# A change to a kernel

A Trainium2 kernel in raw Bass. Each change is traced through the code before it is run; then its result is given, and at the end why.

## The inputs

From the reference program:

~~~python
kernel_name = 'mk_early_fusion_d1_tok_img1024_r4_8daf4b'
~~~

The reference program's inputs, by name, type and shape:

~~~text
x: float32 [32, 3, 96, 96]
txt: float32 [32, 32, 256]
L0_tok_ln1_g: float32 [768]
L0_tok_ln1_b: float32 [768]
L0_tok_W_proj: float32 [768, 256]
L0_tok_b_proj: float32 [256]
L0_tok_ln2_g: float32 [256]
L0_tok_ln2_b: float32 [256]
L0_tok_cls_token: float32 [1, 1, 256]
L0_tok_pos_emb: float32 [1, 37, 256]
L0_attn_q_w: float32 [16, 64, 256]
L0_attn_q_b: float32 [16, 1, 64]
L0_attn_k_w: float32 [16, 64, 256]
L0_attn_k_b: float32 [16, 1, 64]
L0_attn_v_w: float32 [16, 64, 256]
L0_attn_v_b: float32 [16, 1, 64]
L0_attn_l_w: float32 [256, 1024]
L0_attn_l_b: float32 [1, 256]
L0_ffn_w_g: float32 [256, 8]
L0_ffn_c_fc: float32 [8, 256, 1024]
L0_ffn_c_proj: float32 [8, 1024, 256]
~~~

## The kernel

This version passes the check below. Parts that the changes do not touch are left out, as marked.

~~~python
from contextlib import ExitStack
import concourse.bass as bass
from concourse import mybir
F32 = mybir.dt.float32
F32R = mybir.dt.float32r
BF16 = mybir.dt.bfloat16
I32 = mybir.dt.int32
U32 = mybir.dt.uint32
ALU = mybir.AluOpType
ACT = mybir.ActivationFunctionType
AX = mybir.AxisListType.X
BATCH, SEQ, D = 32, 69, 256
NPATCH, NTXT, PD = 36, 32, 768
HEADS, HD = 16, 64
NEXP, FF, TOPK = 8, 1024, 2
# ... lines 16 to 18 left out
EPS = 1e-5
SCALE = HD ** -0.5
KD = D // 128
KP = PD // 128
# ... lines 23 to 30 stand in the diff
TPG = 3
TR = GT // TPG
TILES = GROUPS * TPG
NQKV = 3 * PAIRS
START = [*range(8), *range(16, 20), *range(8, 16), *range(20, NQKV)]
UNITS = 2 * BPG
UH = HEADS // 2
UP = UH // 2
ROW = D + 1 + NEXP
NSLOT = NEXP * CAP
XR = CAP // 6
XT = CAP // XR
HALVES = ((0, CAP // 2 + CAP // 2 % 2), (CAP // 2 + CAP // 2 % 2, CAP))
CHOICES = TOPK * NEXP
# ... lines 45 to 48 left out
def runs(first, count):
    found = []
    for b in range(BPG):
        n = 0
        while n < count:
            t, r = divmod(b * SEQ + first + n, TR)
            m = min(count - n, TR - r)
# ... lines 56 to 63 stand in the diff
        self.i, self.k, self.span = i, k, span
    def of(self, f):
        if self.k is None:
            return f(self.i)
        return self.k * (f(self.i + self.span) - f(self.i)) + f(self.i)
def sweep(eng, body, n, head, tail, span):
    for i in range(head):
        body(Step(i))
    with eng.Fori(0, (n - head - tail) // span) as k:
        for i in range(head, head + span):
            body(Step(i, k, span))
    for i in range(n - tail, n):
        body(Step(i))
def wait(eng, sem, step, f):
    assert step.k is None or f(step.i) >= 0
    if step.k is not None or f(step.i) > 0:
        eng.wait_ge(sem, step.of(f))
def wait_apart(eng, sem, step, f):
    wait(eng, sem, step, f)
    if step.k is not None:
        eng.nop(nofuse=True)
# ... lines 85 to 93 left out
def group_uses(g, u):
# ... lines 95 to 101 left out
    if g + 1 < GROUPS:
        if u == 0:
            uses += [("xt", g + 1, c) for c in range(KD)]
        uses += [("qkv", g + 1, c) for c in qkv_of(u)]
    return uses
# ... lines 107 to 113 stand in the diff
        def sb(name, shape, dt=F32, stack=ctx):
            return stack.enter_context(nc.sbuf_tensor(name, shape, dt))
        def sem(name):
            return ctx.enter_context(nc.semaphore(name))
        pair = [ctx.enter_context(nc.psum_tensor(f"pair{i}", [128, 2, 512], F32)) for i in range(2)]
        shared = [ctx.enter_context(nc.psum_tensor(f"shared{i}", [128, 512], F32)) for i in range(2)]
        vt_ps = ctx.enter_context(nc.psum_tensor("vt_ps", [128, 512], F32))
        ct_ps = ctx.enter_context(nc.psum_tensor("ct_ps", [128, 512], F32))
        ident = sb("ident", [128, 128])
        rows = sb("rows", [TR, TILES, D])
        ids = sb("ids", [TR, TILES, 1], I32)
        xg1 = sb("xg1", [XR, XT, ROW])
        pos_sb = sb("pos_sb", [TR, TPG, D])
# ... lines 127 to 132 stand in the diff
        place_of = sb("place_of", [XR, NEXP, XT])
        sent = sb("sent", [TR, TPG, ROW])
# ... lines 135 to 154 left out
        found = sb("found", [XR, NEXP, XT])
        found_ix = [sb(f"found_ix{i}", [XR, XT], I32) for i in range(2)]
        bmem = ctx.enter_context(ExitStack())
        wq_hi = sb("wq_hi", [128, KD, NQKV * 128], F32R, bmem)
        wq_lo = sb("wq_lo", [128, KD, NQKV * 128], F32R, bmem)
        wl_hi = sb("wl_hi", [128, PAIRS, D], F32R, bmem)
        wl_lo = sb("wl_lo", [128, PAIRS, D], F32R, bmem)
        qkv = [sb(f"qkv{i}", [128, NQKV, GT], F32, bmem) for i in range(2)]
        ctx_hi = sb("ctx_hi", [128, PAIRS, GT], F32R, bmem)
        ctx_lo = sb("ctx_lo", [128, PAIRS, GT], F32R, bmem)
        bq_sb = sb("bq_sb", [128, NQKV], F32, bmem)
# ... lines 166 to 184 stand in the diff
        flat1 = qkv[1][:, :, :].rearrange("p c n -> p (c n)")
        wq_raw = flat1[:, 0:KD * NQKV * 128].rearrange("p (k n) -> p k n", k=KD)
        wl_raw = flat0[:, 0:PAIRS * D].rearrange("p (k n) -> p k n", k=PAIRS)
# ... lines 188 to 196 stand in the diff
            xT_hi = sb("xT_hi", [128, KD, GT], F32R, smem)
            xT_lo = sb("xT_lo", [128, KD, GT], F32R, smem)
            expo = [sb(f"expo{i}", [SEQ, UH, SEQ], F32, smem) for i in range(2)]
            vals = [sb(f"vals{i}", [SEQ, UH, HD], F32, smem) for i in range(2)]
            top = sb("top", [SEQ, UH], F32, smem)
# ... lines 202 to 209 left out
            n_rs = sb("n_rs", [TR, TPG], F32, smem)
            m_stat = sb("m_stat", [TR, TPG, 6], F32, smem)
            m_mv = sb("m_mv", [TR, TPG, 2], F32, smem)
            m_rs = sb("m_rs", [TR, TPG], F32, smem)
        bmem.close()
        with ExitStack() as cmem:
# ... lines 216 to 223 left out
            act_f = [sb(f"act_f{i}", [128, CAP], F32, cmem) for i in range(2)]
            act_hi = sb("act_hi", [128, KF, CAP], F32R, cmem)
# ... lines 226 to 243 stand in the diff
        s_vt, s_score, s_top, s_sub, s_exp, s_zs, s_zi, s_val, s_ctx, s_c_hi, s_c_lo = (
            sem(n) for n in ("s_vt", "s_score", "s_top", "s_sub", "s_exp", "s_zs", "s_zi", "s_val", "s_ctx", "s_c_hi", "s_c_lo"))
        s_h2, s_h2_out, s_m_ln, s_x2 = (sem(n) for n in ("s_h2", "s_h2_out", "s_m_ln", "s_x2"))
        s_pick, s_place, s_found, s_found_ix, s_chosen, s_rank, s_gap, s_egap, s_prob, s_ids, s_fill, s_sent = (
            sem(n) for n in ("s_pick", "s_place", "s_found", "s_found_ix", "s_chosen", "s_rank", "s_gap", "s_egap",
                             "s_prob", "s_ids", "s_fill", "s_sent"))
        s_fcl, s_pjl, s_fc_hi, s_fc_lo, s_pj_hi, s_pj_lo = (
            sem(n) for n in ("s_fcl", "s_pjl", "s_fc_hi", "s_fc_lo", "s_pj_hi", "s_pj_lo"))
        s_xg = [sem(f"s_xg{i}") for i in range(2)]
        s_xe, s_xe_hi, s_xe_lo, s_mid, s_gelu, s_act_hi, s_act_lo, s_y, s_yrow, s_added = (
            sem(n) for n in ("s_xe", "s_xe_hi", "s_xe_lo", "s_mid", "s_gelu", "s_act_hi", "s_act_lo", "s_y", "s_yrow", "s_added"))
        y_banks = [shared[0], shared[1], pair[0][:, 0, :], pair[0][:, 1, :], shared[0], shared[1]]
        def use(kind, step, shift, c):
            bank = USE[(kind, step.i + shift, c)][0]
# ... lines 258 to 325 stand in the diff
                    for e in range(NEXP):
                        for k in range(TOPK):
                            sp.dma_start(slots[e, :, k, :, :], xg[1][:, :, :]).then_inc(s_fill, 16)
                g = st.of(lambda i: i)
                wait_apart(sp, s_h2, st, lambda i: i + 1)
                sp.dma_start(out_tile[:, bass.ds(g * TPG, TPG), :], h2[:, :, :]).then_inc(s_h2_out, 16)
# ... lines 332 to 342 left out
            def stage_d(st):
                if st.i + 1 < NEXP:
# ... lines 345 to 348 left out
                    load_pj(bass.ds(nxt, 1))
            sweep(sp, stage_d, NEXP, 1, 1, 2)
            sp.wait_ge(s_h2_out, 16 * GROUPS)
            sp.wait_ge(s_added, 16 * XT * NEXP)
# ... lines 353 to 358 stand in the diff
            pool.memset(xg[1][:, :, D:D + 1].bitcast(I32), FAR).then_inc(s_zeros, 1)
            pool.memset(ones[:, :], 1.0).then_inc(s_masks, 1)
            pool.memset(tri[:, :], 1.0).then_inc(s_masks, 1)
            pool.memset(minus1[:, :], -1.0).then_inc(s_masks, 1)
            pool.wait_ge(s_masks, 3)
            pool.affine_select(out=tri[:, :], in_=tri[:, :], compare_op=ALU.is_gt, fill=0.0, base=0,
                               pattern=[[1, TR]], channel_multiplier=-1).then_inc(s_masks, 1)
            pool.iota(carry[:, :], pattern=[[NSLOT, TOPK], [CAP, NEXP]], base=0, channel_multiplier=0,
                      allow_small_or_imprecise_dtypes=True).then_inc(s_masks, 1)
            pool.iota(expert[:, :, :], pattern=[[0, TPG], [1, NEXP]], base=0, channel_multiplier=0,
                      allow_small_or_imprecise_dtypes=True).then_inc(s_masks, 1)
            pool.iota(limit[:, :, :, :], pattern=[[0, TPG], [NSLOT, TOPK], [CAP, NEXP]], base=CAP, channel_multiplier=0,
                      allow_small_or_imprecise_dtypes=True).then_inc(s_masks, 1)
# ... lines 372 to 427 stand in the diff
            def weigh(st, shift):
                def before(n):
                    wait(pool, s_prob, st, lambda i: 6 * (i + shift) + n)
                wait(pool, s_pick, st, lambda i: PICKS * (i + shift + 1))
                pool.tensor_tensor(gap[:, :], best[:, 1, :], best[:, 0, :], ALU.subtract).then_inc(s_gap, 1)
# ... lines 433 to 457 left out
            def stage_b(st):
# ... lines 459 to 466 left out
                    weigh(st, -1)
                if st.i == 0:
# ... lines 469 to 475 stand in the diff
            weigh(Step(GROUPS), -1)
            send(Step(GROUPS), -1)
# ... lines 478 to 486 left out
            def stage_d(st):
# ... lines 488 to 493 left out
                for t in range(XT):
                    wait_apart(pool, s_yrow, st, lambda i: XT * i + t + 1)
                    pool.indirect_dma_start(out, bass.IndirectOffsetOnAxis(ap=xg[p][:, t, D:D + 1].bitcast(U32), axis=0),
                                            yrow[p][:, t, :], None, bounds_check=TOKENS - 1, oob_is_err=False,
                                            compute_op=ALU.add).then_inc(s_added, 16)
# ... lines 499 to 533 stand in the diff
                act.activation(qkv[(st.i + shift) % 2][:, c, :], shared[bank][:, 0:GT], ACT.Identity,
                               bias=bq_sb[:, c:c + 1]).then_inc(s_free[bank], 1)
# ... lines 536 to 550 left out
            def put_y(st, shift):
                for c in range(KD):
                    bank, nth = use("proj", st, shift, c)
                    wait(act, s_full[bank], st, nth)
                    act.activation(yT[:, c, :], shared[bank][:, 0:GT], ACT.Identity,
                                   bias=bl_sb[:, c:c + 1]).then_inc(s_free[bank], 1)
# ... lines 557 to 632 left out
                    put_xe(st, 1)
# ... lines 634 to 674 stand in the diff
                    return [rows[:, g * TPG + t, 0:D] for t in range(TPG)]
                return [rows[:, bass.ds(g * TPG + t, 1), 0:D].rearrange("p o d -> p (o d)") for t in range(TPG)]
# ... lines 677 to 688 left out
            def low_wl(h):
                dve.wait_ge(s_wl_hi, h + 1)
                w = slice(h * PAIRS // 2, (h + 1) * PAIRS // 2)
                dve.tensor_tensor(wl_lo[:, w, :], wl_raw[:, w, :], f32(wl_hi[:, w, :]), ALU.subtract).then_inc(s_wl_lo, 1)
            def norm_in_end(st, shift):
                src = rows_of(st, shift)
                wait(dve, s_n_rs, st, lambda i: i + shift + 1)
                for t in range(TPG):
# ... lines 697 to 735 stand in the diff
                    wait(dve, s_xT_hi, st, lambda i: KD * (i + shift) + c + 1)
                    dve.tensor_tensor(xT_lo[:, c, :], shared[bank][:, 0:GT], f32(xT_hi[:, c, :]), ALU.subtract)\
                        .then_inc(s_xT_lo, 1)
                    dve.wait_ge(s_xT_lo, st.of(lambda i: KD * (i + shift) + c + 1))
# ... lines 740 to 973 left out
        def _(pe):
            def three(dst, terms, first=True, last=True):
                for n, (l_hi, l_lo, r_hi, r_lo) in enumerate(terms):
                    pe.matmul(dst, l_hi, r_hi, start=(first and n == 0), stop=False)
# ... lines 978 to 1011 stand in the diff
                return bank
            def taken(st, kind, shift, blocks):
                for bank in range(2):
                    mine = [c for c in blocks if USE[(kind, st.i + shift, c)][0] == bank]
                    if mine:
                        wait(pe, s_free[bank], st, lambda i: USE[(kind, i + shift, mine[-1])][1])
            def ready(st, kind, nxt, shift):
                if use(kind, st, shift, KD - 1)[0] != use(nxt, st, shift, 0)[0]:
                    taken(st, kind, shift, [KD - 1])
            def turn_x(st, shift, blocks=range(KD)):
                wait(pe, s_xn, st, lambda i: i + shift + 1)
                for c in blocks:
                    bank = free(st, "xt", shift, c)
                    for t in range(TPG):
                        done = pe.transpose(shared[bank][:, t * TR:(t + 1) * TR], xn[:, t, c * 128:(c + 1) * 128],
# ... lines 1027 to 1071 left out
            def turn_y(st, shift):
                ready(st, "proj", "ytr", shift)
                for n, tiles in enumerate((range(1), range(1, TPG))):
                    bank = free(st, "ytr", shift, n)
                    for t in tiles:
                        for c in range(KD):
                            at = (t - tiles[0]) * D + c * 128
                            done = pe.transpose(shared[bank][0:TR, at:at + 128], yT[:, c, t * TR:(t + 1) * TR], ident[:, :])
                    done.then_inc(s_full[bank], 1)
            def turn_x2(st, shift):
                wait(pe, s_x2, st, lambda i: i + shift + 1)
                for c in range(KD):
                    bank = free(st, "x2t", shift, c)
                    for t in range(TPG):
                        done = pe.transpose(shared[bank][:, t * TR:(t + 1) * TR], sent[:, t, c * 128:(c + 1) * 128],
                                            ident[0:TR, 0:TR])
                    done.then_inc(s_full[bank], 1)
            def logit(st, shift):
                ready(st, "x2t", "logit", shift)
                bank = free(st, "logit", shift, 0)
                for t in range(TPG):
                    for c in range(KD):
                        done = pe.matmul(shared[bank][0:TR, t * NEXP:(t + 1) * NEXP], x2T[:, c, t * TR:(t + 1) * TR],
                                         wg_sb[:, c, :], start=(c == 0), stop=(c == KD - 1))
                done.then_inc(s_full[bank], 1)
            def count(st, shift):
                wait(pe, s_chosen, st, lambda i: i + shift + 1)
                bank = free(st, "rank", shift, 0)
                for t in range(TPG):
                    for b in range(t + 1):
                        pe.matmul(shared[bank][0:TR, t * CHOICES:(t + 1) * CHOICES], (tri[:, :] if b == t else ones[:, 0:TR]),
                                  chosen_b[:, b, :], start=(b == 0), stop=(b == t))
                for b in range(TPG):
                    done = pe.matmul(shared[bank][0:XR, TPG * CHOICES:(TPG + 1) * CHOICES], ones[:, :],
# ... lines 1106 to 1115 stand in the diff
                    score(Step(0), 0)
            pe.wait_ge(s_const, 48)
            pe.wait_ge(s_wl_lo, 2)
            pe.wait_ge(s_masks, 5)
# ... lines 1120 to 1211 left out
    w_qkv = np.concatenate([np.stack([q, k], 1).reshape(2 * PAIRS, 128, D), v]).transpose(2, 0, 1).reshape(D, NQKV * 128)
    q, k, v = blocks(L0_attn_q_b), blocks(L0_attn_k_b), blocks(L0_attn_v_b)
    b_qkv = np.concatenate([np.stack([q, k], 1).reshape(2 * PAIRS, 128), v.reshape(PAIRS, 128)]).T
    inputs = dict(
        patches=p, txt=txt, ln1_g=np.asarray(L0_tok_ln1_g).reshape(KP, 128).T,
        ln1_b=np.asarray(L0_tok_ln1_b).reshape(KP, 128).T, w_proj=L0_tok_W_proj,
        b_proj=np.asarray(L0_tok_b_proj).reshape(1, D), ln2_g=np.asarray(L0_tok_ln2_g).reshape(1, D),
        ln2_b=np.asarray(L0_tok_ln2_b).reshape(1, D), cls=np.asarray(L0_tok_cls_token).reshape(1, D),
        pos=np.asarray(L0_tok_pos_emb).reshape(NPATCH + 1, D), w_qkv=w_qkv, b_qkv=b_qkv,
        w_l=np.asarray(L0_attn_l_w).T, b_l=np.asarray(L0_attn_l_b).reshape(KD, 128).T, w_g=L0_ffn_w_g,
# ... lines 1222 to 1231 left out
~~~

## The check

Each version is built for the chip and then run in the instruction-level simulator with its race detector on. The run must end, and the outputs must be finite and agree with the reference within bounds. A version can fail by a data race, a semaphore race, a deadlock, NaN or inf, wrong values, a read of memory that it has not written, or a refusal by the build. The simulator fills memory that was never written with NaN and refuses most reads of bytes that still belong to an earlier tile. The race detector takes semaphore waits and drains, with what follows from them, as order. Queue order serves between TensorE's matmuls and transposes, except in the row-tile case below; on another engine it does not order a compute instruction's write after an earlier compute instruction's read, whatever the distance. It also counts as data races, when nothing orders them, two engines on one PSUM bank and 32-partition quadrant, reads included; two matmuls from different row tiles of one tiling mode into one bank and quadrant; and two Pool instructions in which different Q7 cores both read or both write the same 16 partitions, the cores being counted from each operand's start partition. A wait on an engine's compute instruction covers its earlier compute instructions. Most reads of SBUF or PSUM bytes last written under another tensor's name are refused, padding included.

## Change 1, to the kernel above

~~~diff
--- before.py
+++ after.py
@@ -23,8 +23,8 @@
 KF = FF // 128
 PAIRS = HEADS // 2
 PT = BATCH * NPATCH // 128
-PIECES = range(2, 8)
-PIECE = 3 * HEADS * HD // len(PIECES)
+PIECE = 3 * HEADS * HD // 6
+A_LN = 3
 BPG = 4
 GROUPS = BATCH // BPG
 GT = BPG * SEQ
@@ -56,8 +56,20 @@
             found.append((b, n, r, t, m))
             n += m
     return found
+def patch_runs(p):
+    found = []
+    for n in range(p * 128, (p + 1) * 128):
+        b, r = divmod(n, NPATCH)
+        t, row = divmod(b * SEQ + 1 + r, TR)
+        if found and found[-1][2] == t and found[-1][3] + found[-1][1] == row:
+            found[-1][1] += 1
+        else:
+            found.append([n - p * 128, 1, t, row])
+    return found
 POS_RUNS = runs(0, 1 + NPATCH)
-PATCH_RUNS = runs(1, NPATCH)
+PATCH_RUNS = [patch_runs(p) for p in range(PT)]
+def moved(p, last):
+    return 16 * sum(len(PATCH_RUNS[i]) for i in range(p, last + 1, 2))
 TEXT_RUNS = runs(1 + NPATCH, NTXT)
 class Step:
     def __init__(self, i, k=None, span=1):
@@ -107,7 +119,6 @@
 def program(nc, patches, txt, ln1_g, ln1_b, w_proj, b_proj, ln2_g, ln2_b, cls, pos,
             w_qkv, b_qkv, w_l, b_l, w_g, c_fc, c_proj, ident_in, out):
     USE = bank_uses()
-    z_dram = nc.dram_tensor("patch_rows", (PT * 128, D), F32, kind="Internal").ap()
     slots_dram = nc.dram_tensor("slot_rows", (TOPK * NSLOT, ROW), F32, kind="Internal").ap()
     ctx = ExitStack()
     with ctx:
@@ -127,6 +138,7 @@
         tri = sb("tri", [TR, TR], BF16)
         ones = sb("ones", [TR, XR], BF16)
         half = sb("half", [128, TPG])
+        root = sb("root", [128, 1])
         minus1 = sb("minus1", [128, TPG])
         expert = sb("expert", [TR, TPG, NEXP])
         limit = sb("limit", [XR, TPG, TOPK, NEXP])
@@ -166,19 +178,22 @@
         bl_sb = sb("bl_sb", [128, KD], F32, bmem)
         wg_sb = sb("wg_sb", [128, KD, NEXP], F32, bmem)
         z_stat = sb("z_stat", [128, 6], F32, bmem)
-        z_mv = sb("z_mv", [128, 2], F32, bmem)
-        z_rs = sb("z_rs", [128, 1], F32, bmem)
+        z_mv = [sb(f"z_mv{i}", [128, 2], F32, bmem) for i in range(2)]
+        z_rs = [sb(f"z_rs{i}", [128, 1], F32, bmem) for i in range(2)]
         z_row = [sb(f"z_row{i}", [128, D], F32, bmem) for i in range(2)]
         g2_sb = sb("g2_sb", [128, D], F32, bmem)
         b2_sb = sb("b2_sb", [128, D], F32, bmem)
-        zb_sb = sb("zb_sb", [128, D], F32, bmem)
+        bp_sb = sb("bp_sb", [2, D], F32, bmem)
         with ExitStack() as amem:
             pT_hi = [sb(f"pT_hi{i}", [128, KP, 128], F32R, amem) for i in range(2)]
             pT_lo = [sb(f"pT_lo{i}", [128, KP, 128], F32R, amem) for i in range(2)]
             a_stat = sb("a_stat", [128, 2, 6], F32, amem)
-            a_mv = sb("a_mv", [128, 2], F32, amem)
-            a_rs = sb("a_rs", [128, 1], F32, amem)
-            a_nb = sb("a_nb", [128, 1], F32, amem)
+            a_mv = [sb(f"a_mv{i}", [128, 2], F32, amem) for i in range(2)]
+            a_var = [sb(f"a_var{i}", [128, 1], F32, amem) for i in range(2)]
+            stat_row = [sb(f"stat_row{i}", [2, 128], F32, amem) for i in range(2)]
+            gain_bias = sb("gain_bias", [128, KP, 2], F32, amem)
+            sums = sb("sums", [2, D], F32, amem)
+            more_patches = sb("more_patches", [128, 2, PD], F32, amem)
             g1_sb = sb("g1_sb", [128, KP], F32, amem)
             b1_sb = sb("b1_sb", [128, KP], F32, amem)
         flat0 = qkv[0][:, :, :].rearrange("p c n -> p (c n)")
@@ -188,9 +203,8 @@
         at = PAIRS * D
         wp_raw = flat0[:, at:at + KP * D].rearrange("p (k n) -> p k n", k=KP)
         at += KP * D
-        patch = [flat0[:, at + i * PD:at + (i + 1) * PD] for i in range(2)]
+        patch = [flat0[:, at + i * PD:at + (i + 1) * PD] for i in range(2)] + [more_patches[:, i, :] for i in range(2)]
         at += 2 * PD
-        b1_wide = flat0[:, at:at + KP * 128].rearrange("p (k n) -> p k n", k=KP)
         wp_hi = ctx_hi[:, :, :].rearrange("p c n -> p (c n)")[:, 0:KP * D].rearrange("p (k n) -> p k n", k=KP)
         wp_lo = ctx_lo[:, :, :].rearrange("p c n -> p (c n)")[:, 0:KP * D].rearrange("p (k n) -> p k n", k=KP)
         with ExitStack() as smem:
@@ -226,18 +240,18 @@
             act_lo = sb("act_lo", [128, KF, CAP], F32R, cmem)
             xg = [sb("xg0", [XR, XT, ROW], F32, cmem), xg1]
             yrow = [sb(f"yrow{i}", [XR, XT, D], F32, cmem) for i in range(2)]
-        s_const, s_wp, s_gain, s_small, s_wll, s_pos, s_ident, s_class, s_text = (
-            sem(n) for n in ("s_const", "s_wp", "s_gain", "s_small", "s_wll", "s_pos", "s_ident", "s_class", "s_text"))
-        s_wql = [sem(f"s_wql{i}") for i in range(2)]
-        s_patch = [sem(f"s_patch{i}") for i in range(2)]
-        s_zdma = [sem(f"s_zdma{i}") for i in range(2)]
+        s_const, s_wp, s_gain, s_bp, s_small, s_wll, s_pos, s_ident, s_class, s_text = (
+            sem(n) for n in ("s_const", "s_wp", "s_gain", "s_bp", "s_small", "s_wll", "s_pos", "s_ident", "s_class", "s_text"))
+        s_wql = [sem(f"s_wql{i}") for i in range(6)]
+        s_patch = [sem(f"s_patch{i}") for i in range(4)]
         s_rows = [sem(f"s_rows{i}") for i in range(2)]
-        s_zeros, s_half, s_masks, s_a_rs, s_a_nb, s_z_rs, s_n_rs, s_m_rs = (
-            sem(n) for n in ("s_zeros", "s_half", "s_masks", "s_a_rs", "s_a_nb", "s_z_rs", "s_n_rs", "s_m_rs"))
-        s_a_ln, s_pn, s_pT, s_pT_hi, s_pT_lo, s_z, s_z1, s_z_ln, s_zn, s_zmul, s_zrow = (
-            sem(n) for n in ("s_a_ln", "s_pn", "s_pT", "s_pT_hi", "s_pT_lo", "s_z", "s_z1", "s_z_ln", "s_zn", "s_zmul", "s_zrow"))
-        s_wp_hi, s_wp_lo, s_wq_hi, s_wq_lo, s_wq_lo2, s_wl_hi, s_wl_lo, s_b1w, s_bw, s_zb = (
-            sem(n) for n in ("s_wp_hi", "s_wp_lo", "s_wq_hi", "s_wq_lo", "s_wq_lo2", "s_wl_hi", "s_wl_lo", "s_b1w", "s_bw", "s_zb"))
+        s_zeros, s_half, s_masks, s_n_rs, s_m_rs = (
+            sem(n) for n in ("s_zeros", "s_half", "s_masks", "s_n_rs", "s_m_rs"))
+        s_a_ln, s_a_std, s_z_rs, s_turned, s_stat, s_pT, s_pT_hi, s_pT_lo, s_z, s_z1, s_z_ln, s_zmul, s_zrow = (
+            sem(n) for n in ("s_a_ln", "s_a_std", "s_z_rs", "s_turned", "s_stat", "s_pT", "s_pT_hi", "s_pT_lo", "s_z", "s_z1", "s_z_ln",
+                             "s_zmul", "s_zrow"))
+        s_wp_hi, s_wp_lo, s_wq_hi, s_wq_lo, s_wq_lo2, s_wl_hi, s_wl_lo, s_gb, s_cs, s_sums = (
+            sem(n) for n in ("s_wp_hi", "s_wp_lo", "s_wq_hi", "s_wq_lo", "s_wq_lo2", "s_wl_hi", "s_wl_lo", "s_gb", "s_cs", "s_sums"))
         s_full = [sem(f"s_full{i}") for i in range(2)]
         s_free = [sem(f"s_free{i}") for i in range(2)]
         s_h, s_n_ln, s_xn, s_xT_hi, s_xT_lo = (sem(n) for n in ("s_h", "s_n_ln", "s_xn", "s_xT_hi", "s_xT_lo"))
@@ -258,68 +272,56 @@
             return bank, lambda i: USE[(kind, i + shift, c)][1]
         def f32(ap):
             return ap.bitcast(F32)
-        def piece(st, shift=0):
-            c = st.of(lambda i: (i + shift - 2) * PIECE)
-            return slice(c, c + PIECE) if st.k is None else bass.ds(c, PIECE)
         every = rows[:, :, :].rearrange("p (g t) d -> p t g d", t=TPG)
         block = ctx.enter_context(nc.Block())
         @block.sync
         def _(sp):
-            sp.dma_start(patch[0], patches[0]).then_inc(s_patch[0], 16)
+            def load_patch(i):
+                if i >= 4:
+                    sp.wait_ge(s_pT, i - 3)
+                    sp.wait_ge(s_a_ln, A_LN * (i - 4) + 1)
+                sp.dma_start(patch[i % 4], patches[i]).then_inc(s_patch[i % 4], 16)
+            def load_wq(n):
+                w = slice(n * PIECE, (n + 1) * PIECE)
+                sp.dma_start(wq_raw[:, :, w], w_qkv.rearrange("(k p) n -> p k n", p=128)[:, :, w]).then_inc(s_wql[n], 16)
+            def move_rows(i):
+                sp.wait_ge(s_zrow, i + 1)
+                for n, m, t, r in PATCH_RUNS[i]:
+                    sp.dma_start(rows[r:r + m, t, :], z_row[i % 2][n:n + m, :]).then_inc(s_rows[i % 2], 16)
+            sp.dma_start(ident[:, :], ident_in).then_inc(s_ident, 16)
+            load_patch(0)
+            sp.dma_start(wp_raw, w_proj.rearrange("(k p) n -> p k n", p=128)).then_inc(s_wp, 16)
             sp.dma_start(g1_sb[:, :], ln1_g).then_inc(s_gain, 16)
             sp.dma_start(b1_sb[:, :], ln1_b).then_inc(s_gain, 16)
-            sp.dma_start(wp_raw, w_proj.rearrange("(k p) n -> p k n", p=128)).then_inc(s_wp, 16)
-            sp.dma_start(ident[:, :], ident_in).then_inc(s_ident, 16)
-            sp.dma_start(patch[1], patches[1]).then_inc(s_patch[1], 16)
+            load_patch(1)
+            sp.wait_ge(s_bp, 1)
+            sp.dma_start(bp_sb[1:2, :], b_proj).then_inc(s_bp, 16)
             sp.dma_start(g2_sb[:, :], ln2_g.broadcast_to([128, D])).then_inc(s_small, 16)
             sp.dma_start(b2_sb[:, :], ln2_b.broadcast_to([128, D])).then_inc(s_small, 16)
-            sp.dma_start(zb_sb[:, :], b_proj.broadcast_to([128, D])).then_inc(s_small, 16)
-            sp.dma_start(bq_sb[:, :], b_qkv).then_inc(s_const, 16)
-            sp.dma_start(bl_sb[:, :], b_l).then_inc(s_const, 16)
-            sp.dma_start(wg_sb[:, :, :], w_g.rearrange("(k p) n -> p k n", p=128)).then_inc(s_const, 16)
+            load_patch(2)
+            load_wq(0)
+            load_patch(3)
+            for b in range(BPG):
+                t, r = divmod(b * SEQ, TR)
+                sp.dma_start(every[r:r + 1, t, :, :], cls.unsqueeze(1).broadcast_to([1, GROUPS, D])).then_inc(s_class, 16)
             txt_seq = txt.rearrange("(g b) s d -> b s g d", b=BPG)
-            def load_rows(st, shift):
-                g = st.of(lambda i: i + shift)
-                for n in range(2):
-                    wait_apart(sp, s_zdma[(st.i + shift + n) % 2], st, lambda i: 16 * ((i + shift + n) // 2 + 1))
-                if st.i + shift >= 2:
-                    wait_apart(sp, s_rows[(st.i + shift) % 2], st, lambda i: 16 * len(PATCH_RUNS) * ((i + shift) // 2))
-                for b, n, r, t, m in PATCH_RUNS:
-                    sp.dma_start(rows[r:r + m, bass.ds(g * TPG + t, 1), 0:D],
-                                 z_dram[bass.ds((g * BPG + b) * NPATCH + n, m), :].rearrange("(m o) d -> m o d", o=1))\
-                      .then_inc(s_rows[(st.i + shift) % 2], 16)
-            def stage_a(st):
-                if st.i + 1 in PIECES:
-                    wait_apart(sp, s_wq_hi, st, lambda i: i - 2)
-                    w = piece(st, 1)
-                    sp.dma_start(wq_raw[:, :, w], w_qkv.rearrange("(k p) n -> p k n", p=128)[:, :, w])\
-                      .then_inc(s_wql[(st.i + 1) % 2], 16)
-                if st.i + 2 < PT:
-                    wait_apart(sp, s_pT, st, lambda i: i + 1)
-                    j = st.of(lambda i: i + 2)
-                    sp.dma_start(patch[st.i % 2], patches[bass.ds(j, 1), :, :].rearrange("o p n -> (o p) n"))\
-                      .then_inc(s_patch[st.i % 2], 16)
-                if st.i == 0:
-                    sp.dma_start(wl_raw, w_l.rearrange("(k p) n -> p k n", p=128)).then_inc(s_wll, 16)
-                if st.i == 1:
-                    for b in range(BPG):
-                        t, r = divmod(b * SEQ, TR)
-                        sp.dma_start(every[r:r + 1, t, :, :], cls.unsqueeze(1).broadcast_to([1, GROUPS, D]))\
-                          .then_inc(s_class, 16)
-                if st.i == 2:
+            for i in range(4, PT):
+                load_wq(i - 3)
+                load_patch(i)
+                move_rows(i - 4)
+                if i == 4:
+                    sp.dma_start(bq_sb[:, :], b_qkv).then_inc(s_const, 16)
+                    sp.dma_start(bl_sb[:, :], b_l).then_inc(s_const, 16)
+                    sp.dma_start(wg_sb[:, :, :], w_g.rearrange("(k p) n -> p k n", p=128)).then_inc(s_const, 16)
+                if i == 5:
                     for b, n, r, t, m in TEXT_RUNS:
                         sp.dma_start(every[r:r + m, t, :, :], txt_seq[b, n:n + m, :, :]).then_inc(s_text, 16)
-                if PT - 2 <= st.i <= PT:
-                    load_rows(Step(st.i), 2 - PT)
-                if st.i >= 2:
-                    j = st.of(lambda i: i - 2)
-                    wait_apart(sp, s_zrow, st, lambda i: i - 1)
-                    sp.dma_start(z_dram[bass.ds(j * 128, 128), :], z_row[st.i % 2][:, :]).then_inc(s_zdma[st.i % 2], 16)
-            sweep(sp, stage_a, PT + 2, 3, 4, 2)
+                if i == 6:
+                    sp.dma_start(wl_raw, w_l.rearrange("(k p) n -> p k n", p=128)).then_inc(s_wll, 16)
+            for i in range(PT - 4, PT):
+                move_rows(i)
             out_tile = out.rearrange("(t p) d -> p t d", p=TR)
             def stage_b(st):
-                if st.i + 3 < GROUPS:
-                    load_rows(st, 3)
                 if st.i == 0:
                     sp.wait_ge(s_zeros, 3)
                     slots = slots_dram.rearrange("(k e t p) n -> e p k t n", k=TOPK, e=NEXP, p=XR)
@@ -353,6 +355,8 @@
         @block.gpsimd
         def _(pool):
             pool.memset(half[:, :], -0.5).then_inc(s_half, 1)
+            pool.memset(root[:, :], 0.5).then_inc(s_half, 1)
+            pool.memset(bp_sb[:, :], 0.0).then_inc(s_bp, 1)
             pool.memset(pos_sb[:, :, :], 0.0).then_inc(s_zeros, 1)
             pool.memset(xg[1][:, :, :], 0.0).then_inc(s_zeros, 1)
             pool.wait_ge(s_zeros, 2)
@@ -372,56 +376,60 @@
             pool.iota(place_of[:, :, :], pattern=[[CAP, NEXP], [XR, XT]], base=0, channel_multiplier=1,
                       allow_small_or_imprecise_dtypes=True).then_inc(s_masks, 1)
             pool.iota(ids[:, :, :], pattern=[[TR, TILES], [0, 1]], base=0, channel_multiplier=1).then_inc(s_masks, 1)
-            def root(rs, st, ready, f, done):
+            def root_of(rs, st, ready, f, done):
                 wait(pool, ready, st, f)
                 pool.tensor_tensor(rs, rs, half[0:rs.shape[0], 0:rs.shape[1]], ALU.pow).then_inc(done, 1)
             def add_positions(st, shift):
                 g = st.of(lambda i: i + shift)
-                wait(pool, s_rows[(st.i + shift) % 2], st, lambda i: 16 * len(PATCH_RUNS) * ((i + shift) // 2 + 1))
                 r = rows[:, g * TPG:(g + 1) * TPG, 0:D] if st.k is None else rows[:, bass.ds(g * TPG, TPG), 0:D]
                 pool.tensor_tensor(r, r, pos_sb[:, :, :], ALU.add).then_inc(s_h, 1)
-            def root_patches(st, shift):
-                root(a_rs[:, :], st, s_a_ln, lambda i: 3 * (i + shift + 1), s_a_rs)
-                pool.tensor_tensor(a_nb[:, :], a_mv[:, 0:1], minus1[:, 0:1], ALU.mult).then_inc(s_a_nb, 1)
-                wait(pool, s_a_nb, st, lambda i: 2 * (i + shift) + 1)
-                wait(pool, s_a_rs, st, lambda i: i + shift + 1)
-                pool.tensor_tensor(a_nb[:, :], a_nb[:, :], a_rs[:, :], ALU.mult).then_inc(s_a_nb, 1)
+            def root_patches(i):
+                pool.wait_ge(s_a_ln, A_LN * (i + 1))
+                pool.tensor_tensor(a_mv[i % 2][:, 1:2], a_var[i % 2][:, :], root[:, :], ALU.pow).then_inc(s_a_std, 1)
+            def root_rows(i):
+                pool.wait_ge(s_z_ln, 3 * (i + 1))
+                pool.tensor_tensor(z_rs[i % 2][:, :], z_rs[i % 2][:, :], half[:, 0:1], ALU.pow).then_inc(s_z_rs, 1)
+            def shift_rows(i):
+                z = z_row[i % 2][:, :]
+                pool.wait_ge(s_zmul, i + 1)
+                pool.tensor_tensor(z, z, b2_sb[:, :], ALU.add).then_inc(s_zrow, 1)
+            def low_wq(n):
+                w = slice(n * PIECE, (n + 1) * PIECE)
+                pool.wait_ge(s_wq_hi, n + 1)
+                pool.tensor_tensor(wq_lo[:, 0, w], wq_raw[:, 0, w], f32(wq_hi[:, 0, w]), ALU.subtract).then_inc(s_wq_lo, 1)
+            def rows_here(last):
+                for p in range(2):
+                    pool.wait_ge(s_rows[p], moved(p, last))
             def root_in(st, shift):
-                root(n_rs[:, :], st, s_n_ln, lambda i: 3 * (i + shift + 1), s_n_rs)
-            def stage_a(st):
-                if st.i == PT - 1:
+                root_of(n_rs[:, :], st, s_n_ln, lambda i: 3 * (i + shift + 1), s_n_rs)
+            pool.wait_ge(s_half, 2)
+            pool.wait_ge(s_masks, 3)
+            for _, n, r, t, m in POS_RUNS:
+                pool.dma_start(pos_sb[r:r + m, t, :], pos[n:n + m, :]).then_inc(s_pos, 16)
+            root_patches(0)
+            root_patches(1)
+            pool.wait_ge(s_small, 32)
+            for i in range(PT + 1):
+                if i < PT:
+                    root_rows(i)
+                if i + 2 < PT:
+                    root_patches(i + 2)
+                if i < PT:
+                    shift_rows(i)
+                if i < 6:
+                    low_wq(i)
+                if i == 7:
                     pool.wait_ge(s_pos, 16 * len(POS_RUNS))
                     pool.wait_ge(s_class, 16 * BPG)
                     pool.wait_ge(s_text, 16 * len(TEXT_RUNS))
+                    rows_here(1)
                     add_positions(Step(0), 0)
-                if st.i == PT:
+                if i == PT:
                     root_in(Step(0), 0)
-                if st.i + 1 < PT:
-                    root_patches(st, 1)
-                if st.i >= 2:
-                    p = st.i % 2
-                    wait(pool, s_zn, st, lambda i: i - 1)
-                    pool.tensor_tensor(z_row[p][:, :], z_row[p][:, :], g2_sb[:, :], ALU.mult).then_inc(s_zmul, 1)
-                    wait(pool, s_zmul, st, lambda i: i - 1)
-                    pool.tensor_tensor(z_row[p][:, :], z_row[p][:, :], b2_sb[:, :], ALU.add).then_inc(s_zrow, 1)
-                if 1 <= st.i <= PT:
-                    root(z_rs[:, :], st, s_z_ln, lambda i: 3 * i, s_z_rs)
-                if st.i in PIECES:
-                    w = piece(st)
-                    wait(pool, s_wq_hi, st, lambda i: i - 1)
-                    pool.tensor_tensor(wq_lo[:, 0, w], wq_raw[:, 0, w], f32(wq_hi[:, 0, w]), ALU.subtract)\
-                        .then_inc(s_wq_lo, 1)
-            pool.wait_ge(s_half, 1)
-            pool.wait_ge(s_masks, 3)
-            root_patches(Step(0), 0)
-            for _, n, r, t, m in POS_RUNS:
-                pool.dma_start(pos_sb[r:r + m, t, :], pos[n:n + m, :]).then_inc(s_pos, 16)
-            pool.wait_ge(s_small, 48)
-            sweep(pool, stage_a, PT + 2, 3, 4, 2)
             def root_mid(st, shift):
                 if st.i + shift >= 1:
                     wait_apart(pool, s_sent, st, lambda i: 16 * TOPK * TPG * (i + shift))
-                root(m_rs[:, :], st, s_m_ln, lambda i: 3 * (i + shift + 1), s_m_rs)
+                root_of(m_rs[:, :], st, s_m_ln, lambda i: 3 * (i + shift + 1), s_m_rs)
                 g = st.of(lambda i: i + shift)
                 t = slice(g * TPG, (g + 1) * TPG) if st.k is None else bass.ds(g * TPG, TPG)
                 pool.tensor_copy(sent[:, :, D:D + 1].bitcast(I32), ids[:, t, :]).then_inc(s_ids, 1)
@@ -469,7 +477,9 @@
                     pool.wait_ge(s_masks, 9)
                 if st.i == 1:
                     pool.wait_ge(s_fill, 16 * TOPK * NEXP)
+            rows_here(2)
             add_positions(Step(0), 1)
+            rows_here(PT - 1)
             sweep(pool, stage_b, GROUPS, 2, 2, 2)
             send(Step(GROUPS), -2)
             root_mid(Step(GROUPS), -1)
@@ -499,35 +509,44 @@
             sweep(pool, stage_d, NEXP, 1, 1, 2)
         @block.scalar
         def _(act):
-            def norm_patches_end(st, shift):
-                p = (st.i + shift) % 2
-                wait(act, s_a_nb, st, lambda i: 2 * (i + shift + 1))
-                act.activation(patch[p], patch[p], ACT.Identity, scale=a_rs[:, 0:1], bias=a_nb[:, 0:1]).then_inc(s_pn, 1)
-            norm_patches_end(Step(0), 0)
+            def high_patches(i):
+                act.wait_ge(s_pT, i + 1)
+                if i >= 2:
+                    act.wait_ge(s_z, i - 1)
+                for h in range(2):
+                    act.activation(pT_hi[i % 2][:, 3 * h:3 * h + 3, :],
+                                   pair[i % 2][:, h, 0:384].rearrange("p (k n) -> p k n", k=3), ACT.Copy).then_inc(s_pT_hi, 1)
+            def put_stats(i):
+                act.wait_ge(s_turned, i + 1)
+                if i >= 2:
+                    act.wait_ge(s_z, i - 1)
+                act.activation(stat_row[i % 2][:, :], vt_ps[0:2, i % 2 * 128:(i % 2 + 1) * 128], ACT.Copy).then_inc(s_stat, 1)
+            def scale_rows(i):
+                z = z_row[i % 2][:, :]
+                act.wait_ge(s_z1, i + 1)
+                act.wait_ge(s_z_rs, i + 1)
+                act.activation(z, z, ACT.Copy, scale=z_rs[i % 2][:, 0:1]).then_inc(s_zmul, 1)
+            def high_wq(n):
+                w = slice(n * PIECE, (n + 1) * PIECE)
+                act.wait_ge(s_wql[n], 16)
+                act.activation(wq_hi[:, :, w], wq_raw[:, :, w], ACT.Copy).then_inc(s_wq_hi, 1)
+            high_patches(0)
             act.wait_ge(s_gain, 32)
             act.wait_ge(s_wp, 16)
             for k in range(KP):
                 act.activation(wp_hi[:, k, :], wp_raw[:, k, :], ACT.Copy, scale=g1_sb[:, k:k + 1]).then_inc(s_wp_hi, 1)
-            def stage_a(st):
-                if st.i < PT:
-                    p = st.i % 2
-                    wait(act, s_pT, st, lambda i: i + 1)
-                    wait(act, s_z, st, lambda i: i - 1)
-                    for h in range(2):
-                        act.activation(pT_hi[p][:, 3 * h:3 * h + 3, :],
-                                       pair[p][:, h, 0:384].rearrange("p (k n) -> p k n", k=3), ACT.Copy)\
-                            .then_inc(s_pT_hi, 1)
-                if st.i in PIECES:
-                    w = piece(st)
-                    wait(act, s_wql[st.i % 2], st, lambda i: 16 * (i // 2))
-                    act.activation(wq_hi[:, :, w], wq_raw[:, :, w], ACT.Copy).then_inc(s_wq_hi, 1)
-                if st.i + 1 < PT:
-                    norm_patches_end(st, 1)
-                if st.i in (PT - 1, PT):
+            put_stats(0)
+            for i in range(PT):
+                if i + 1 < PT:
+                    high_patches(i + 1)
+                    put_stats(i + 1)
+                scale_rows(i)
+                if i < 6:
+                    high_wq(i)
+                if i >= PT - 2:
                     act.wait_ge(s_wll, 16)
-                    w = slice((st.i - PT + 1) * 4, (st.i - PT + 2) * 4)
+                    w = slice((i - PT + 2) * 4, (i - PT + 3) * 4)
                     act.activation(wl_hi[:, w, :], wl_raw[:, w, :], ACT.Copy).then_inc(s_wl_hi, 1)
-            sweep(act, stage_a, PT + 2, 3, 4, 2)
             def put_qkv(st, shift, c):
                 bank, nth = use("qkv", st, shift, c)
                 wait(act, s_full[bank], st, nth)
@@ -634,41 +653,40 @@
             sweep(act, stage_d, NEXP, 1, 1, 2)
         @block.vector
         def _(dve):
-            def norm_patches(st, shift):
-                p = (st.i + shift) % 2
-                wait(dve, s_patch[p], st, lambda i: 16 * ((i + shift) // 2 + 1))
-                x = patch[p]
+            def norm_patches(i):
+                dve.wait_ge(s_patch[i % 4], 16 * (i // 4 + 1))
+                x = patch[i % 4]
                 for h in range(2):
                     stats = dve.bn_stats(a_stat[:, h, :], x[:, h * 384:(h + 1) * 384])
                 stats.then_inc(s_a_ln, 1)
-                wait(dve, s_pn, st, lambda i: i + shift)
-                wait_apart(dve, s_a_ln, st, lambda i: 3 * (i + shift) + 1)
-                dve.bn_aggr(a_mv[:, :], a_stat[:, :, :].rearrange("p a b -> p (a b)")).then_inc(s_a_ln, 1)
-                wait(dve, s_a_ln, st, lambda i: 3 * (i + shift) + 2)
-                dve.tensor_scalar(a_rs[:, :], a_mv[:, 1:2], EPS, None, ALU.add).then_inc(s_a_ln, 1)
-            def low_patches(st):
-                p = st.i % 2
+                if i >= 2:
+                    dve.wait_ge(s_turned, i - 1)
+                dve.wait_ge(s_a_ln, A_LN * i + 1)
+                dve.bn_aggr(a_mv[i % 2][:, :], a_stat[:, :, :].rearrange("p a b -> p (a b)")).then_inc(s_a_ln, 1)
+                dve.wait_ge(s_a_ln, A_LN * i + 2)
+                dve.tensor_scalar(a_var[i % 2][:, :], a_mv[i % 2][:, 1:2], EPS, None, ALU.add).then_inc(s_a_ln, 1)
+            def low_patches(i):
                 for h in range(2):
-                    wait(dve, s_pT_hi, st, lambda i: 2 * i + h + 1)
-                    dve.tensor_tensor(pT_lo[p][:, 3 * h:3 * h + 3, :],
-                                      pair[p][:, h, 0:384].rearrange("p (k n) -> p k n", k=3),
-                                      f32(pT_hi[p][:, 3 * h:3 * h + 3, :]), ALU.subtract).then_inc(s_pT_lo, 1)
-            def norm_z(st):
-                p = (st.i - 1) % 2
+                    dve.wait_ge(s_pT_hi, 2 * i + h + 1)
+                    dve.tensor_tensor(pT_lo[i % 2][:, 3 * h:3 * h + 3, :],
+                                      pair[i % 2][:, h, 0:384].rearrange("p (k n) -> p k n", k=3),
+                                      f32(pT_hi[i % 2][:, 3 * h:3 * h + 3, :]), ALU.subtract).then_inc(s_pT_lo, 1)
+            def norm_z(i):
+                p = i % 2
                 z = z_row[p][:, :]
-                wait(dve, s_z, st, lambda i: i)
-                wait(dve, s_zdma[p], st, lambda i: 16 * ((i - 1) // 2))
-                dve.tensor_tensor(z, shared[p][:, 0:D], zb_sb[:, :], ALU.add).then_inc(s_z1, 1)
-                wait(dve, s_z1, st, lambda i: i)
-                dve.bn_stats(z_stat[:, :], z).then_inc(s_z_ln, 1)
-                wait_apart(dve, s_z_ln, st, lambda i: 3 * (i - 1) + 1)
-                dve.bn_aggr(z_mv[:, :], z_stat[:, :]).then_inc(s_z_ln, 1)
-                wait(dve, s_z_ln, st, lambda i: 3 * (i - 1) + 2)
-                dve.tensor_scalar(z_rs[:, :], z_mv[:, 1:2], EPS, None, ALU.add).then_inc(s_z_ln, 1)
-            def norm_z_end(st):
-                z = z_row[st.i % 2][:, :]
-                wait(dve, s_z_rs, st, lambda i: i - 1)
-                dve.tensor_scalar(z, z, z_mv[:, 0:1], z_rs[:, 0:1], ALU.subtract, ALU.mult).then_inc(s_zn, 1)
+                raw = shared[p][:, 0:D]
+                dve.wait_ge(s_z, i + 1)
+                dve.bn_stats(z_stat[:, :], raw).then_inc(s_z_ln, 1)
+                dve.wait_ge(s_z_ln, 3 * i + 1)
+                dve.bn_aggr(z_mv[p][:, :], z_stat[:, :]).then_inc(s_z_ln, 1)
+                dve.wait_ge(s_z_ln, 3 * i + 2)
+                if i >= 2:
+                    dve.wait_ge(s_zmul, i - 1)
+                dve.scalar_tensor_tensor(z_rs[p][:, :], a_var[p][:, :], EPS, z_mv[p][:, 1:2], ALU.mult, ALU.add).then_inc(s_z_ln, 1)
+                dve.wait_ge(s_small, 32)
+                if i >= 2:
+                    dve.wait_ge(s_rows[p], moved(p, i - 2))
+                dve.scalar_tensor_tensor(z, raw, z_mv[p][:, 0:1], g2_sb[:, :], ALU.subtract, ALU.mult).then_inc(s_z1, 1)
             def rows_of(st, shift):
                 g = st.of(lambda i: i + shift)
                 if st.k is None:
@@ -697,39 +715,36 @@
                     done = dve.tensor_scalar(xn[:, t, :], src[t], n_mv[:, t, 0:1], n_rs[:, t:t + 1],
                                              ALU.subtract, ALU.mult)
                 done.then_inc(s_xn, 1)
-            norm_patches(Step(0), 0)
+            norm_patches(0)
+            low_patches(0)
             dve.wait_ge(s_gain, 32)
-            dve.tensor_copy(b1_wide, b1_sb[:, :].unsqueeze(2).broadcast_to([128, KP, 128])).then_inc(s_b1w, 1)
+            dve.tensor_scalar(gain_bias[:, :, 0], g1_sb[:, :], -1.0, None, ALU.mult).then_inc(s_gb, 1)
+            dve.tensor_copy(gain_bias[:, :, 1], b1_sb[:, :]).then_inc(s_gb, 1)
             for k in range(KP):
                 dve.wait_ge(s_wp_hi, k + 1)
                 dve.scalar_tensor_tensor(wp_lo[:, k, :], wp_raw[:, k, :], g1_sb[:, k:k + 1], f32(wp_hi[:, k, :]),
                                          ALU.mult, ALU.subtract).then_inc(s_wp_lo, 1)
-            def stage_a(st):
-                if st.i + 1 < PT:
-                    norm_patches(st, 1)
-                if st.i >= 2:
-                    norm_z_end(st)
-                if st.i < PT:
-                    low_patches(st)
-                if st.i == 1:
-                    dve.wait_ge(s_bw, 1)
-                    dve.wait_ge(s_small, 48)
-                    dve.tensor_tensor(zb_sb[:, :], zb_sb[:, :], vt_ps[:, 0:D], ALU.add).then_inc(s_zb, 1)
-                    dve.wait_ge(s_zb, 1)
-                if 1 <= st.i <= PT:
-                    norm_z(st)
-                if st.i == PT - 1:
+            norm_patches(1)
+            for i in range(PT + 1):
+                if i + 1 < PT:
+                    low_patches(i + 1)
+                if i == 0:
+                    dve.wait_ge(s_cs, 1)
+                    dve.wait_ge(s_bp, 17)
+                    dve.tensor_tensor(sums[:, :], ct_ps[0:2, 0:D], bp_sb[:, :], ALU.add).then_inc(s_sums, 1)
+                if i < PT:
+                    norm_z(i)
+                if i + 2 < PT:
+                    norm_patches(i + 2)
+                if 1 <= i <= 6:
+                    w = slice((i - 1) * PIECE, i * PIECE)
+                    dve.wait_ge(s_wq_hi, i)
+                    dve.tensor_tensor(wq_lo[:, 1, w], wq_raw[:, 1, w], f32(wq_hi[:, 1, w]), ALU.subtract).then_inc(s_wq_lo2, 1)
+                if i == PT - 1:
                     norm_in(Step(0), 0)
-                if st.i == PT:
+                if i == PT:
                     norm_in_end(Step(0), 0)
-                if st.i in PIECES:
-                    w = piece(st)
-                    wait(dve, s_wq_hi, st, lambda i: i - 1)
-                    dve.tensor_tensor(wq_lo[:, 1, w], wq_raw[:, 1, w], f32(wq_hi[:, 1, w]), ALU.subtract)\
-                        .then_inc(s_wq_lo2, 1)
-                if st.i == PT:
                     low_wl(0)
-            sweep(dve, stage_a, PT + 2, 3, 4, 2)
             def low_xT(st, shift):
                 for c in range(KD):
                     bank, nth = use("xt", st, shift, c)
@@ -978,34 +993,47 @@
                     pe.matmul(dst, l_hi, r_lo, start=False, stop=False)
                     done = pe.matmul(dst, l_lo, r_hi, start=False, stop=(last and n == len(terms) - 1))
                 return done
-            def turn_patches(st, shift):
-                p = (st.i + shift) % 2
-                wait(pe, s_pn, st, lambda i: i + shift + 1)
-                wait(pe, s_pT_lo, st, lambda i: 2 * (i + shift - 1))
+            def turn_patches(i):
+                pe.wait_ge(s_patch[i % 4], 16 * (i // 4 + 1))
+                if i >= 2:
+                    pe.wait_ge(s_pT_lo, 2 * (i - 1))
                 for k in range(KP):
-                    done = pe.transpose(pair[p][:, k // 3, k % 3 * 128:(k % 3 + 1) * 128],
-                                        patch[p][:, k * 128:(k + 1) * 128], ident[:, :])
+                    done = pe.transpose(pair[i % 2][:, k // 3, k % 3 * 128:(k % 3 + 1) * 128],
+                                        patch[i % 4][:, k * 128:(k + 1) * 128], ident[:, :])
                 done.then_inc(s_pT, 1)
-            def project(st):
-                p = st.i % 2
-                wait(pe, s_pT_lo, st, lambda i: 2 * (i + 1))
-                wait(pe, s_z1, st, lambda i: i - 1)
+            def turn_stats(i):
+                pe.wait_ge(s_a_std, i + 1)
+                if i >= 2:
+                    pe.wait_ge(s_stat, i - 1)
+                pe.transpose(vt_ps[0:2, i % 2 * 128:(i % 2 + 1) * 128], a_mv[i % 2][:, :], ident[:, :]).then_inc(s_turned, 1)
+            def project(i):
+                p = i % 2
+                pe.wait_ge(s_pT_lo, 2 * (i + 1))
+                if i >= 2:
+                    pe.wait_ge(s_z1, i - 1)
                 three(shared[p][:, 0:D], [(pT_hi[p][:, k, :], pT_lo[p][:, k, :], wp_hi[:, k, :], wp_lo[:, k, :])
-                                          for k in range(KP)]).then_inc(s_z, 1)
+                                          for k in range(KP)], last=False)
+                if i == 0:
+                    pe.wait_ge(s_sums, 1)
+                pe.wait_ge(s_stat, i + 1)
+                pe.matmul(shared[p][:, 0:D], stat_row[p][:, :], sums[:, :], start=False, stop=True).then_inc(s_z, 1)
             pe.wait_ge(s_ident, 16)
-            turn_patches(Step(0), 0)
-            pe.wait_ge(s_b1w, 1)
+            turn_patches(0)
+            turn_patches(1)
+            turn_stats(0)
+            pe.wait_ge(s_gb, 2)
             pe.wait_ge(s_wp, 16)
             for k in range(KP):
-                done = pe.matmul(vt_ps[:, 0:D], b1_wide[:, k, :], wp_raw[:, k, :], start=(k == 0), stop=(k == KP - 1))
-            done.then_inc(s_bw, 1)
+                done = pe.matmul(ct_ps[0:2, 0:D], gain_bias[:, k, :], wp_raw[:, k, :], start=(k == 0), stop=(k == KP - 1))
+            done.then_inc(s_cs, 1)
             pe.wait_ge(s_wp_lo, KP)
-            def stage_a(st):
-                if st.i + 1 < PT:
-                    turn_patches(st, 1)
-                if st.i < PT:
-                    project(st)
-            sweep(pe, stage_a, PT + 2, 3, 4, 2)
+            project(0)
+            turn_stats(1)
+            for i in range(1, PT):
+                if i + 1 < PT:
+                    turn_patches(i + 1)
+                    turn_stats(i + 1)
+                project(i)
             def free(st, kind, shift, c):
                 bank, nth = use(kind, st, shift, c)
                 wait(pe, s_free[bank], st, lambda i: nth(i) - 1)
@@ -1106,10 +1134,9 @@
                                      chosen_b[:, b, :], start=(b == 0), stop=(b == TPG - 1))
                 done.then_inc(s_full[bank], 1)
             pe.wait_ge(s_z1, PT)
-            pe.wait_ge(s_zb, 1)
             turn_x(Step(0), 0)
-            pe.wait_ge(s_wq_lo, len(PIECES))
-            pe.wait_ge(s_wq_lo2, len(PIECES))
+            pe.wait_ge(s_wq_lo, 6)
+            pe.wait_ge(s_wq_lo2, 6)
             for n, c in enumerate(START):
                 project_qkv(Step(0), 0, c)
                 if n == 9:
~~~

### Trace

**Step 1. The diff in order.**
- Constants: `PIECE` = 512, `A_LN = 3`. `patch_runs` and `moved` replace one run list, and PT = 9.
- `z_dram` goes, so patch rows now move directly from `z_row` to `rows`.
- Buffers: `root`, `bp_sb`, pairs `z_mv`, `z_rs`, `a_mv`, `a_var`, `stat_row`, then `gain_bias`, `sums`, `more_patches`. `patch` becomes four slots.
- Semaphores: `s_bp`, `s_a_std`, `s_turned`, `s_stat`, `s_gb`, `s_cs`, `s_sums`; six `s_wql`, four `s_patch`.
- sync: unrolled loads and `move_rows`. gpsimd: `root_patches`, `root_rows`, `shift_rows`, `low_wq`, `rows_here`.
- scalar: `high_patches`, `put_stats`, `scale_rows`, `high_wq`. vector: `norm_patches`, `norm_z` and the `sums` add.
- tensor: `turn_patches` on raw patches, `turn_stats` into `vt_ps`, column sums into `ct_ps`, and a K=2 matmul closing `project`.

**Step 2. Is the algebra still the reference?** `sums` row 0 is -(g1 W) and row 1 is b1 W + b_proj, because `bp_sb` is zeroed and row 1 loaded. `stat_row` is [mean; std], since `root_patches` writes `a_var ** 0.5` over the variance column. Thus raw = std * z. `z_rs` holds `a_var*EPS + var(raw)`, which is std² (EPS + var z), and its power -0.5 cancels std. Then (raw - mean) * g2, times `z_rs`, plus b2 gives the layer norm. The values agree.

**Step 3. Are new bytes written before they are read?** `bp_sb`: the memset gives `s_bp` 1, sync waits 1 and its DMA adds 16, and vector waits 17. `gain_bias`: two writes, `pe.wait_ge(s_gb, 2)`. `root` and `half`: Pool waits `s_half` 2. `sums`: `pe.wait_ge(s_sums, 1)` in `project(0)`. `g2_sb` is covered by 32 on `s_small`. No unwritten read appears here.

**Step 4. Patch slots.** Slot 0 is refilled by `load_patch(4)` after `s_pT` 1 and `s_a_ln` 1. These are the two readers: the transposes, and the second `bn_stats`, whose increment covers the first. For i=8 the waits are `s_pT` 5 and `s_a_ln` 13. `norm_patches(4)` posts 13, so reuse is ordered.

**Step 5. Can a `s_rows` wait be met by the wrong DMA?** `rows_here(1)` asks `s_rows[0]` for patch 0 only, while patches 2, 4 and 6 also increment it. But `norm_z(2)` does `dve.wait_ge(s_rows[p], moved(p, i - 2))` before writing `z_row[0]`, and the DMA of patch 2 follows `s_zrow` 3. Patch 2 therefore starts only after patch 0 has landed. The same gate holds for each later pair, including patch 8. Group 0 needs patch rows 0..143, which is patches 0 and 1; group 1 needs 144..287, patches 1 and 2. Both are waited for.

**Step 6. Small statistics on the Vector engine.** Does `norm_patches(2)` overwrite `a_var[0]` while `norm_z(0)` reads it? Before that write it waits `s_a_ln` 8, posted by its own later `bn_aggr`, which covers the earlier read. Pool's read in `root_patches(0)` is covered by `s_turned` 1, since `turn_stats(0)` waited for `s_a_std` 1. `a_mv[0]` is covered by the same wait.

**Step 7. Deadlock.** `project(0)` needs `s_sums`; vector reaches that add after `low_patches(1)`, which needs `high_patches(1)`, issued on scalar after `put_stats(0)`. `turn_patches(1)` precedes all of it on the tensor queue. `turn_stats(2)` needs `s_a_std` 3, posted by Pool in trip 0 after `norm_z(0)`. `norm_z(2)` needs `move_rows(0)`, at sync's trip i=4, behind `load_patch(4)`, whose waits are early. No cycle shows.

**Step 8. Pair and shared banks.** For each h, scalar reads bank h of `pair`, then vector reads it after `s_pT_hi` 2i+h+1. Tensor rewrites it after `s_pT_lo` 2(i-1). `shared[p]` is rewritten after `s_z1` i-1, posted by its last reader. These are ordered.

**Step 9. `vt_ps`.** The tensor is [128, 512] float32, 2 KiB per partition: one bank. Both halves are in it, on partitions 0:2, quadrant 0. Write: `pe.transpose(vt_ps[0:2, i % 2 * 128:...])`. Read: `act.activation(stat_row[i % 2][:, :], vt_ps[0:2, ...], ACT.Copy)`. Disjoint columns do not help: the Trainium skill's PSUM page says a tensor write and a scalar read in one bank and quadrant collide even at disjoint columns.

Does something order `turn_stats(i+1)` after `put_stats(i)`? The direct wait is `pe.wait_ge(s_stat, i - 1)`, which gives only slot reuse: `turn_stats(2)` waits for `s_stat` 1, so `put_stats(0)`.

First trips. `turn_stats(1)` follows `project(0)`, which waits `s_stat` 1, so `put_stats(0)` is finished. Next come `turn_patches(2)`, `turn_stats(2)` and `project(1)`. Only `project(1)` waits `s_stat` 2. `put_stats(1)` may begin at `s_turned` 2, posted by `turn_stats(1)`.

**Step 10. An indirect order?** `turn_patches(2)` waits `s_patch[2]` and `s_pT_lo` 2, both independent of `put_stats(1)`. `turn_stats(2)` waits `s_a_std` 3: Pool's `root_patches(2)` follows `root_rows(0)` and needs `s_a_ln` 9. Vector's `norm_patches(2)` follows `low_patches(1)` and `norm_z(0)`, and waits `s_turned` 1. `low_patches(1)` depends on `high_patches(1)`, which scalar issues before `put_stats(1)`. `scale_rows(0)`, issued after `put_stats(1)`, posts `s_zmul` 1; Pool consumes it in `shift_rows(0)`, after `root_patches(2)`. No chain reaches.

Middle trip: `turn_stats(5)` has `s_stat` 4 through `project(3)`, while `put_stats(4)` needs `s_stat` 5 to be known finished. Pool's `root_patches(5)` is in trip 3, behind `shift_rows(2)`, so `s_zmul` 3 and `scale_rows(2)`, which scalar issues after `put_stats(3)`. That is one short. Last: `turn_stats(8)` against `put_stats(7)` is the same. The bank is shared by two engines without order.

**Step 11. Remaining places.** `ct_ps` is read by vector after `s_cs`, and `project(0)` waits for that read. Later uses of `vt_ps` follow `project(8)`, which waits `s_stat` 9. The K=2 fp32 matmul joins an open group with `start=False`, which is legal.

**Step 12. Weighing.** The arithmetic, row moves and slot reuse hold. The double-buffered halves of `vt_ps` share a bank and quadrant, and from `turn_stats(2)` on the transpose is unordered against the scalar copy of the other half. The forecast is a data race reported as a PSUM bank conflict, met early in the patch stage. The remaining doubt is whether the detector needs the two accesses to overlap in time.

Verdict before the run: it fails with a data race (chance of passing: 14 in 100).

### Result

The version failed with a data race.

~~~text
PsumBankConflict: PSUM bank conflict (core 0): PE WRITE(vt_ps) and the earlier Activation READ(vt_ps) both use PSUM bank 6, partitions 0-31, and nothing orders them: the earlier instruction is Activation instruction #12 and engine PE is only synchronized with Activation instructions through #11.
Prior Instruction I-974 : ACT Activation wait:S[s_turned]>=2 out=[dt.float32@stat_row1_set:[[128, 2], [1, 128]]] in=[dt.float32@vt_ps_set+128:[[512, 2], [1, 128]], 0, 1, 0] func=ActivationFunctionType.Copy  update:S[s_stat]++1
Current Instruction I-3729 :  PE Matmult wait:S[s_stat]>=1 out=[dt.float32@vt_ps_set:[[512, 2], [1, 128]]] in=[dt.float32@ident_set:[[128, 128], [1, 128]], dt.float32@a_mv0_set:[[2, 128], [1, 2]]] start_tensor_calc=True stop_tensor_calc=True is_transpose=True tile_size=(128, 32) tile_position=(0, 0)  update:S[s_turned]++1
~~~

## Trying a fix

Steps 9 and 10 found it: I-3729 is `turn_stats(2)`, waiting only `s_stat` 1. I-974 is `put_stats(1)`, Activation instruction #12, reading the other half of `vt_ps` in bank 6; PE is synchronized through #11. Each transpose from `turn_stats(1)` on must wait for the preceding copy.

~~~diff
--- before.py
+++ after.py
@@ -1004,6 +1004,6 @@
             def turn_stats(i):
                 pe.wait_ge(s_a_std, i + 1)
-                if i >= 2:
-                    pe.wait_ge(s_stat, i - 1)
+                if i >= 1:
+                    pe.wait_ge(s_stat, i)
                 pe.transpose(vt_ps[0:2, i % 2 * 128:(i % 2 + 1) * 128], a_mv[i % 2][:, :], ident[:, :]).then_inc(s_turned, 1)
             def project(i):
~~~

`turn_stats(i)` now waits for `put_stats(i - 1)`, the last scalar read of the bank, so every transpose is ordered after it. That copy needs `turn_stats(i - 1)` and, from the third patch on, `project(i - 3)`. The `scale_rows(i - 3)` ahead of it on the scalar queue needs the same projection. All are already issued on the tensor queue, so no cycle shows. The risk left is another fault in the rewritten patch stage or the row moves that the early stop hid. Chance of passing: 83 in 100.

The patched version passed the check.

The run confirms that waiting for the preceding copy closes the conflict and that nothing behind it fails the check; the patched version was not run on a chip. The patch cures the fault and keeps both column halves in `vt_ps`. It gives up the overlap of `turn_stats(i)` with `put_stats(i - 1)`, which one bank cannot allow. From `turn_stats(2)` on, the product matmuls of `project(i - 1)`, queued behind the transpose, now come after that copy too, where before only their closing matmul waited for it. At `turn_stats(1)` the wait repeats one that `project(0)` already made. The printed code shows no other place to mend.

## Why change 1 failed

The rule is that two engines on one PSUM bank and quadrant need an order. The check and the Trainium skill's PSUM page both give it. Before change 1 the patch stage put a single product in `vt_ps`: vector read it after `s_bw`, and scalar did not read it there. The page says overlapping accesses raise `PSUM_COLLISION` and corrupt reads, so a chip is exposed as well; whether they overlap in time there is not run.

The trace in hindsight. Steps 9 and 10 decided it, and both hold: they named the very pair in the message and showed that no indirect chain reaches `put_stats(1)`. Step 12's doubt is settled: the message argues from missing synchronization, without any measured overlap in time. Step 11 called the K=2 matmul legal without a cited rule; the patched version, which keeps it, passed the check, and a chip is not run. The trace named no second fault, and the run showed none.

To carry over. When a change double-buffers TensorE output as column halves of one PSUM bank in the same quadrant, check that each TensorE write is ordered, before or after, against every access by another engine to either half, because the hazard goes by bank and quadrant.
